# A change to a kernel

A Trainium2 kernel in Tile. Each change is traced through the code before it is run; then its result is given, and at the end why.

## The inputs

From the reference program:

~~~python
kernel_name = 'mk_cond_resid_d2_seqx_r8_66e575'
~~~

The reference program's inputs, by name, type and shape:

~~~text
x: float32 [8, 128, 512]
itok_B_0_15: int32 [8]
itok_Bx16_0_63: int32 [8, 16]
itok_B_207_1644: int32 [8]
L0_cond_weight: float32 [16, 512, 512]
L1_cond_Wq: float32 [4096, 512]
L1_cond_Wk: float32 [1024, 512]
L1_cond_Wv: float32 [1024, 512]
L1_cond_Wo: float32 [512, 4096]
L1_cond_q_norm_w: float32 [128]
L1_cond_k_norm_w: float32 [128]
L1_cond_k_cache: float32 [64, 32, 8, 128]
L1_cond_v_cache: float32 [64, 32, 8, 128]
~~~

## The kernel

This version passes the check below.

~~~python
import math
from contextlib import ExitStack
import numpy as np
import concourse.bass as bass
import concourse.tile as tile
from concourse import mybir
from concourse.masks import make_identity
from concourse._compat import with_exitstack
FP = mybir.dt.float32
I32 = mybir.dt.int32
AF = mybir.ActivationFunctionType
ALU = mybir.AluOpType
AX = mybir.AxisListType
PSUM = bass.MemoryType.PSUM
P = 128
B = 8
S = 128
HID = 512
KC = HID // P
D = 128
HQ, HK = 32, 8
REP = HQ // HK
PAGES, PSIZE, NPP = 64, 32, 16
L = NPP * PSIZE
LC = L // P
LA = L + S
Q4 = P // 4
NC = LA // P
QK = LA // 4
NADAPT = 16
G = 4
GK = HK // G
GQ = HQ // G
THETA = 10000.0
EPS = 1e-6
SCALE = 1.0 / float(np.sqrt(D))
FAR = 1e30
TWO_PI_1 = 6.28125
TWO_PI_2 = math.floor((2 * math.pi - TWO_PI_1) * 2**20) / 2**20
TWO_PI_3 = 2 * math.pi - TWO_PI_1 - TWO_PI_2
ROUND = 1.5 * 2**23
PI_BELOW = 3.1415925
@with_exitstack
def lora_then_paged_attention(
    ctx: ExitStack,
    tc: tile.TileContext,
    x: bass.AP,
    adapter_ids: bass.AP,
    block_table: bass.AP,
    seqlens: bass.AP,
    lora_w: bass.AP,
    wq: bass.AP,
    wk: bass.AP,
    wv: bass.AP,
    wo: bass.AP,
    q_norm_w: bass.AP,
    k_norm_w: bass.AP,
    k_cache: bass.AP,
    v_cache: bass.AP,
    inv_freq: bass.AP,
    out: bass.AP,
):
    nc = tc.nc
    H2 = D // 2
    GW = GK * D
    def pool(name, bufs=1, **kw):
        return ctx.enter_context(tc.tile_pool(name=name, bufs=bufs, **kw))
    const = pool("const")
    wts = pool("wts")
    stage = pool("stage", 3)
    facing = pool("facing", 2)
    lora = pool("lora")
    cache = pool("cache")
    values_p = pool("values", 2)
    news = pool("news", 3)
    work = pool("work")
    probs = pool("probs", 3)
    turned = pool("turned", 2)
    pts = pool("pts")
    small = pool("small", 2)
    xch = pool("xch", 3, space=bass.MemoryType.DRAM)
    ps_sc = pool("ps_sc", 2, space=PSUM)
    ps_mm = pool("ps_mm", 4, space=PSUM)
    ctx.enter_context(tc.manual_schedule())
    ids_i = const.tile([P, B], I32, name="ids_i")
    acc = [const.tile([P, HID], FP, name=f"acc_{b}") for b in range(B)]
    x1T = [const.tile([P, KC, S], FP, name=f"x1T_{b}") for b in range(B)]
    def load_x(b, eng=None):
        (eng or nc.sync).dma_start(out=acc[b], in_=x[b])
    load_x(0, nc.scalar)
    len_i = const.tile([P, B], I32, name="len_i")
    nc.scalar.dma_start(out=len_i, in_=seqlens.partition_broadcast(P))
    ivf = const.tile([P, H2], FP, name="ivf")
    nc.scalar.dma_start(out=ivf, in_=inv_freq.partition_broadcast(P))
    def weight_rows(kind, g, n, m=1):
        if kind == "kv":
            src = wk if n < 2 else wv
            lo = g * GW + (n % 2) * P
            return src[lo : lo + m * P, :]
        if kind in ("q0", "q1"):
            lo = (g * GQ + 4 * int(kind[1])) * D + n * P
            return wq[lo : lo + m * P, :]
        half = int(kind[1])
        lo = (g * GQ + 4 * half) * D
        return wo[n * P : (n + m) * P, lo : lo + 4 * D]
    raw = {}
    first = {}
    for kind, pl, tag in (("kv", turned, "tp"), ("lora", turned, "tp"), ("q0", pts, "pT")):
        t = pl.tile([P, 4, REP, QK], FP, tag=tag, name=f"raw_{kind}")
        first[kind] = t.rearrange("p a r k -> p (a r k)")[:, 0 : 4 * HID]
    t = wts.tile([P, 4, 4, 4, Q4], FP, tag="o1", name="raw_q1")
    first["q1"] = t.rearrange("p n b c j -> p (n b c j)")
    def load_first(kind, n, m, eng):
        eng.dma_start(
            out=first[kind][:, n * 512 : (n + m) * 512].rearrange("p (n i) -> p n i", n=m),
            in_=weight_rows(kind, 0, n, m).rearrange("(n p) i -> p n i", p=P),
        )
        for k in range(n, n + m):
            raw[kind, 0, k] = first[kind][:, k * 512 : (k + 1) * 512]
    lraw = {}
    def load_lora(b, dst):
        n = nc.values_load(
            adapter_ids.unsqueeze(0)[:, b : b + 1],
            engines=[mybir.EngineType.SP],
            min_val=0,
            max_val=NADAPT - 1,
            skip_runtime_bounds_check_because="an adapter's number is below the number of adapters",
        )
        lraw[b] = dst
        nc.sync.dma_start(
            out=dst.rearrange("p (j i) -> p j i", j=4),
            in_=lora_w[bass.ds(n, 1), :, :].rearrange("m (p j) i -> p (m j) i", j=4),
        )
    def lora_tile(b):
        t = lora.tile([P, 4, REP, QK], FP, tag="raw", name=f"lraw_{b}")
        return t.rearrange("p a r k -> p (a r k)")[:, 0 : 4 * HID]
    load_lora(0, first["lora"])
    load_first("kv", 0, 2, nc.sync)
    load_first("kv", 2, 2, nc.scalar)
    load_first("q0", 0, 4, nc.sync)
    load_x(1)
    load_lora(1, lora_tile(1))
    load_first("q1", 0, 4, nc.sync)
    load_x(2)
    for k in range(2):
        for n in range(4):
            t = (acc, x1T)[k][B - 4 + n]
            raw[f"o{k}", 0, n] = t if k == 0 else t.rearrange("p c s -> p (c s)")
            nc.sync.dma_start(out=raw[f"o{k}", 0, n], in_=weight_rows(f"o{k}", 0, n))
    nc.scalar.dma_start(out=ids_i, in_=adapter_ids.partition_broadcast(P))
    bt_i = work.tile([P, 4, S], I32, tag="oT0", name="bt_i")
    bt_i = bt_i.rearrange("p a s -> p (a s)")[:, 0 : 4 * B * LC].rearrange("p (c q) -> p c q", q=4)
    nc.scalar.dma_start(
        out=bt_i.rearrange("p c q -> p (c q)"),
        in_=block_table.rearrange("b n -> (b n)").partition_broadcast(P),
    )
    wn = const.tile([P, 2, D], FP, name="wn")
    par = const.tile([P, 1], I32, name="par")
    nc.gpsimd.iota(par, pattern=[[0, 1]], base=0, channel_multiplier=1)
    ident = const.tile([P, P], FP, name="ident")
    make_identity(nc, ident)
    inner = const.tile([P, 1], FP, name="inner")
    quad = const.tile([P, 1], FP, name="quad")
    for a in range(4):
        rows = slice(Q4 * a, Q4 * a + Q4)
        nc.gpsimd.iota(
            inner[rows, :],
            pattern=[[0, 1]],
            base=0,
            channel_multiplier=1,
            allow_small_or_imprecise_dtypes=True,
        )
        nc.gpsimd.memset(quad[rows, :], float(a))
    key_no = const.tile([P, 4, LC, Q4], FP, name="key_no")
    nc.gpsimd.iota(
        key_no,
        pattern=[[1, 4], [P, LC], [4, Q4]],
        base=0,
        channel_multiplier=0,
        allow_small_or_imprecise_dtypes=True,
    )
    mhalf = const.tile([P, GQ + GK], FP, name="mhalf")
    nc.gpsimd.memset(mhalf, -0.5)
    masks = [const.tile([P, 4, NC, Q4], FP, name=f"mask_{n}") for n in range(2)]
    for m in masks:
        nc.gpsimd.memset(m[:, :, LC, :], 0.0)
    nc.gpsimd.dma_start(out=wn[:, 1, :], in_=k_norm_w.partition_broadcast(P))
    nc.gpsimd.dma_start(out=wn[:, 0, :], in_=q_norm_w.partition_broadcast(P))
    lora_ix = const.tile([P, B], I32, name="lora_ix")
    lora_rows = lora_w.rearrange("m (p j) i -> (m p) (j i)", j=4)
    def gather_lora(b):
        lraw[b] = lora_tile(b)
        nc.gpsimd.indirect_dma_start(
            out=lraw[b],
            out_offset=None,
            in_=lora_rows,
            in_offset=bass.IndirectOffsetOnAxis(ap=lora_ix[:, b : b + 1], axis=0),
        )
    steps = [(g, b) for g in range(G) for b in range(B)]
    last = len(steps) - 1
    TR = 0.11
    turns_at = {}
    def at(i, s, early, f, n=4):
        turns_at.setdefault((i + s // 8, s % 8), []).append((early, n * TR, f))
    for i, (g, b) in enumerate(steps):
        if i == 0:
            at(i, 1, True, lambda: turn_x1(1))
            at(i, 3, False, lambda: turn_q(0, 1))
            at(i, 7, False, lambda: turn_q(1, 0))
            for n, h in enumerate((5, 6, 6, 7)):
                at(i, h, False, lambda n=n: turn_weights(("o0", 0, n)))
            for n, h in enumerate((7, 8, 9, 10)):
                at(i, h, False, lambda n=n: turn_weights(("o1", 0, n)))
        if i == last:
            at(i - 1, 6, False, lambda: turn_q(last, 0))
            at(i, 2, True, lambda: turn_q(last, 1))
        at(i, 2, True, lambda i=i: turn_k(i, 1), 1)
        if i < last:
            at(i, 6 if i else 7, False, lambda i=i: turn_k(i + 1, 0), 1)
        if g == 0 and b + 2 < B:
            at(i, 0, True, lambda b=b: turn_x(b + 2))
            for c in range(KC):
                at(i, c if i else c + 2, False, lambda b=b, c=c: turn_lora(b + 2, c))
            at(i, 8 if i else 9, True, lambda b=b: turn_x1(b + 2))
    for turns in turns_at.values():
        turns.sort(key=lambda t: not t[0])
    turns_of, turn_when, reads_at = [], {}, {}
    def read_at(slot, key):
        reads_at.setdefault(slot, []).append(key)
    for g in range(1, G):
        before = 8 * B * (g - 1)
        for k, kind in enumerate(("kv", "q0", "q1")):
            for n in range(4):
                turn_when[before + 9 + 5 * (4 * k + n) // 2] = len(turns_of)
                turns_of.append((kind, g, n))
                read_at(before + 8 * (B - 2) + (2, 4, 6)[k] + n, (kind, g, n))
        for n, slot in enumerate((39, 42, 45, 62, 64, 66, 68, 70)):
            key = (f"o{n // 4}", g, n % 4)
            turn_when[before + slot] = len(turns_of)
            turns_of.append(key)
            read_at(8 * (B * g + 1) + n - n // 4 * 2, key)
    loaded = [0]
    def load_next(eng=nc.scalar):
        if loaded[0] < len(turns_of):
            key = turns_of[loaded[0]]
            loaded[0] += 1
            t = stage.tile([P, 512], FP, tag="st", name="st_{}_{}_{}".format(*key))
            eng.dma_start(out=t, in_=weight_rows(*key))
            raw[key] = t
    val_ix = const.tile([P, G, B * LC], I32, name="val_ix")
    key_ix = const.tile([P, G, B * LC], I32, name="key_ix")
    rows_of = {}
    def row_parts():
        sel = const.tile([P, 3], FP, name="sel")
        for k in range(3):
            nc.vector.tensor_scalar(sel[:, k : k + 1], inner, 8.0 * (k + 1), None, ALU.is_ge)
        sk = const.tile([P, 1], FP, name="sk")
        nc.vector.scalar_tensor_tensor(
            out=sk, in0=inner, scalar=4.0, in1=quad, op0=ALU.mult, op1=ALU.add
        )
        for k in range(3):
            nc.vector.scalar_tensor_tensor(
                out=sk, in0=sel[:, k : k + 1], scalar=-32.0, in1=sk, op0=ALU.mult, op1=ALU.add
            )
        nc.vector.tensor_scalar(sk, sk, float(G), None, ALU.mult)
        sv = const.tile([P, 1], FP, name="sv")
        nc.vector.tensor_scalar(sv, inner, float(G), None, ALU.mult)
        temp = work.tile([P, 4, S], FP, tag="oT1", name="pages").rearrange("p h d -> p (h d)")
        bt_f = temp[:, 0 : 4 * B * LC].rearrange("p (c q) -> p c q", q=4)
        rows_of.update(sel=sel, sk=sk, sv=sv, bt_f=bt_f)
        for k, name in enumerate(("key", "step", "val")):
            rows_of[name] = temp[:, (4 + k) * B * LC : (5 + k) * B * LC]
    def row_numbers():
        sel, sk, sv, bt_f = (rows_of[n] for n in ("sel", "sk", "sv", "bt_f"))
        key, step, val = (rows_of[n] for n in ("key", "step", "val"))
        nc.vector.tensor_copy(bt_f, bt_i)
        for k in range(3):
            nc.gpsimd.tensor_tensor(step, bt_f[:, :, k + 1], bt_f[:, :, k], ALU.subtract)
            nc.gpsimd.tensor_scalar(step, step, sel[:, k : k + 1], 1.0, ALU.mult, ALU.mult)
            nc.gpsimd.tensor_tensor(key, key if k else bt_f[:, :, 0], step, ALU.add)
        nc.gpsimd.tensor_scalar(key, key, float(PSIZE * G), sk, ALU.mult, ALU.add)
        for r in range(4):
            rows = slice(32 * r, 32 * r + 32)
            nc.gpsimd.tensor_scalar(
                val[rows, :], bt_f[rows, :, r], float(PSIZE * G), sv[rows, :], ALU.mult, ALU.add
            )
    def row_tables(groups):
        for g in groups:
            nc.vector.tensor_scalar(key_ix[:, g, :], rows_of["key"], float(g), None, ALU.add)
            nc.vector.tensor_scalar(val_ix[:, g, :], rows_of["val"], float(g), None, ALU.add)
    CW = const.tile([P, 2, B, D], FP, name="CW")
    SW = const.tile([P, 2, B, D], FP, name="SW")
    len_f = const.tile([P, B], FP, name="len_f")
    rope = {}
    def table_set(func):
        nc.scalar.activation(rope["one"], rope["one"], func)
    rope["one"] = const.tile([P, 1], FP, name="one")
    nc.gpsimd.memset(rope["one"], 0.0)
    def rope_angles():
        nc.vector.tensor_copy(len_f, len_i)
        par_f = const.tile([P, 1], FP, name="par_f")
        nc.vector.tensor_copy(par_f, par)
        pos = const.tile([P, B], FP, name="pos")
        nc.vector.tensor_scalar(pos, len_f, par_f, None, ALU.add)
        def temp(tag):
            t = work.tile([P, 4, D], FP, tag=tag, name=f"rope_{tag}")
            return t.rearrange("p h (u d) -> p (h u) d", u=2)
        ang, turns, sin, cos = temp("q0"), temp("q1"), temp("tq0"), temp("sw")
        nc.vector.tensor_tensor(
            ang,
            pos.unsqueeze(2).to_broadcast([P, B, H2]),
            ivf.unsqueeze(1).to_broadcast([P, B, H2]),
            ALU.mult,
        )
        nc.vector.tensor_scalar(turns, ang, 1.0 / (2 * math.pi), ROUND, ALU.mult, ALU.add)
        nc.vector.tensor_scalar(turns, turns, ROUND, None, ALU.subtract)
        for part in (TWO_PI_1, TWO_PI_2, TWO_PI_3):
            nc.vector.scalar_tensor_tensor(
                out=ang, in0=turns, scalar=-part, in1=ang, op0=ALU.mult, op1=ALU.add
            )
        nc.vector.tensor_scalar(ang, ang, PI_BELOW, -PI_BELOW, ALU.min, ALU.max)
        nc.scalar.activation(sin, ang, AF.Sin)
        nc.scalar.activation(cos, ang, AF.Abs)
        rope["sin"], rope["cos"] = sin, cos
    def rope_cos():
        cos = rope["cos"]
        nc.vector.tensor_scalar(cos, cos, -1.0, math.pi / 2, ALU.mult, ALU.add)
        nc.scalar.activation(cos, cos, AF.Sin)
        table_set(AF.Exp)
    def rope_table(n):
        sin, cos = rope["sin"], rope["cos"]
        if n == 0:
            nc.vector.tensor_scalar(wn[:, 0, :], wn[:, 0, :], -SCALE, None, ALU.mult)
        w1 = wn[:, n, 0:H2].unsqueeze(1).to_broadcast([P, B, H2])
        w2 = wn[:, n, H2:D].unsqueeze(1).to_broadcast([P, B, H2])
        nc.vector.tensor_tensor(SW[:, n, :, H2:D], sin, w1, ALU.mult)
        nc.vector.scalar_tensor_tensor(
            out=SW[:, n, :, 0:H2], in0=sin, scalar=-1.0, in1=w2, op0=ALU.mult, op1=ALU.mult
        )
        nc.vector.tensor_tensor(CW[:, n, :, 0:H2], cos, w1, ALU.mult)
        nc.vector.tensor_tensor(CW[:, n, :, H2:D], cos, w2, ALU.mult)
    pending, later, to_write = [], [], []
    UNIT = 0.86
    def transposed(name, blocks, dsts, copy=None, spare=False):
        if spare:
            t = ps_sc.tile([P, 1024], FP, tag="sc", name=name)[:, 0:HID]
        else:
            t = ps_mm.tile([P, HID], FP, tag="mm", name=name)
        t = t.rearrange("p (c n) -> p c n", c=4)
        for j, blk in enumerate(blocks):
            nc.tensor.transpose(t[:, j, :], blk, ident)
        for dst, lo, n in dsts:
            (copy or nc.scalar.copy)(dst, t[:, lo : lo + n, :])
    def chunks(ap):
        return [ap[:, c * P : (c + 1) * P] for c in range(KC)]
    wT = {}
    def turn_weights(key, copy=nc.scalar.copy):
        kind, a, n = key
        if n == 0:
            wT[kind] = wts.tile([P, 4, 4, 4, Q4], FP, tag=kind, name=f"w_{kind}_{a}")
        t = ps_mm.tile([P, HID], FP, tag="mm", name="wt_{}_{}_{}".format(*key))
        rows = raw.pop(key)
        for c in range(KC):
            nc.tensor.transpose(t[:, c * P : (c + 1) * P], rows[:, c * P : (c + 1) * P], ident)
        copy(
            wT[kind][:, n, :, :, :].rearrange("p b c j -> p c b j"),
            t.rearrange("p (c b j) -> p c b j", c=4, b=4),
        )
    def weights_of(kind, c):
        return wT[kind].rearrange("p n b c j -> p (n b) c j")[:, :, c, :]
    w_dram = {}
    def send_weights(kind, a, n):
        t = facing.tile([P, 4, 4, Q4], FP, tag="tw", name=f"tw_{kind}_{a}_{n}")
        nc.vector.transpose(t, raw.pop((kind, a, n)).rearrange("p (c i a) -> p a c i", c=4, a=4))
        if n == 0:
            w_dram[kind, a] = xch.tile([4, 4, P, 4 * Q4], FP, tag=f"xw_{kind}", name=f"xw_{kind}_{a}")
        return lambda: nc.scalar.dma_start(
            out=w_dram[kind, a][n].rearrange("b (i a) x -> (b i) (a x)", a=4),
            in_=t.rearrange("p a c j -> p (a c j)"),
        )
    def receive_weights(kind, a, n):
        if n == 0:
            wT[kind] = wts.tile([P, 4, 4, 4, Q4], FP, tag=kind, name=f"w_{kind}_{a}")
        nc.scalar.dma_start(
            out=wT[kind][:, n, :, :, :].rearrange("p b c j -> p b (c j)"),
            in_=w_dram[kind, a][n].rearrange("b p x -> p b x"),
        )
    def turn_lora(b, c, copy=None, spare=False):
        if c == 0:
            wT["lora"] = lora.tile([P, KC, 4, P], FP, tag="wT", name=f"wT_{b}")
        rows = lraw[b].rearrange("p (j i) -> p j i", j=4)
        transposed(
            f"lw_{b}_{c}",
            [rows[:, j, c * P : (c + 1) * P] for j in range(4)],
            [(wT["lora"][:, c, :, :], 0, 4)],
            copy,
            spare,
        )
    def turn_x(b, copy=None):
        transposed(f"x_{b}", chunks(acc[b]), [(x1T[b], 0, 4)], copy)
    def turn_x1(b, copy=None):
        transposed(f"x1_{b}", chunks(acc[b]), [(x1T[b], 0, 4)], copy)
    def group(name, pieces, after, width=HID):
        y = [None]
        def piece(k, operands):
            if k == 0:
                if len(pending) > 1:
                    run(pending)
                y[0] = ps_mm.tile([P, HID], FP, tag="mm", name=name)[:, 0:width]
            lhsT, rhs = operands()
            nc.tensor.matmul(y[0], lhsT=lhsT, rhs=rhs, start=(k == 0), stop=(k == len(pieces) - 1))
            if k == len(pieces) - 1:
                after(y[0])
        return [(UNIT, lambda k=k, o=o: piece(k, o)) for k, o in enumerate(pieces)]
    def add_to_acc(b, store=False, half=None):
        cols = slice(0, HID) if half is None else slice(256 * half, 256 * half + 256)
        def after(y):
            def add():
                nc.vector.tensor_tensor(acc[b][:, cols], y, acc[b][:, cols], ALU.add)
                if store:
                    (nc.scalar if half else nc.sync).dma_start(
                        out=out[b][:, cols], in_=acc[b][:, cols]
                    )
            pending.append(add)
        return after
    def lora_y(b):
        def after(y):
            def add():
                a = acc[b].rearrange("s (p j) -> s j p", j=4)
                nc.vector.tensor_tensor(a, y.rearrange("s (j p) -> s j p", j=4), a, ALU.add)
            pending.append(add)
        return group(
            f"y_{b}",
            [
                lambda c=c: (x1T[b][:, c, :], wT["lora"][:, c, :, :].rearrange("k j p -> k (j p)"))
                for c in range(KC)
            ],
            after,
        )
    k_rows = k_cache.rearrange("n s (g h) d -> (n s g) (h d)", g=G)
    v_rows = v_cache.rearrange("n s (g h) d -> (n s g) (h d)", g=G)
    class Step:
        def __init__(self):
            self.kT, self.qT, self.q, self.pT, self.oT = {}, {}, {}, {}, {}
            self.scaled = set()
    st = [Step() for _ in steps]
    def gather(i, dst, src, rows, c):
        g, b = steps[i]
        at = b * LC + c
        nc.gpsimd.indirect_dma_start(
            out=dst[:, c, :],
            out_offset=None,
            in_=src,
            in_offset=bass.IndirectOffsetOnAxis(ap=rows[:, g, at : at + 1], axis=0),
        )
    def gather_k(i, c):
        s = st[i]
        if c == 0:
            s.kc = cache.tile([P, LC, GW], FP, tag="kc", name=f"kc_{i}")
        gather(i, s.kc, k_rows, key_ix, c)
    def gather_v(i, c):
        s = st[i]
        if c == 0:
            s.vc = values_p.tile([P, LC, GW], FP, tag="vc", name=f"vc_{i}")
        gather(i, s.vc, v_rows, val_ix, c)
    def make_mask(i):
        b = steps[i][1]
        nc.vector.tensor_scalar(
            masks[i % 2][:, :, 0:LC, :], key_no, len_f[:, b : b + 1], FAR, ALU.is_ge, ALU.mult
        )
    by_pe = {(0, 0), (0, 1), (1, 0), (last, 0), (last, 1)}
    def rotate(i, y, dst, ss, table, n, between=None):
        b = steps[i][1]
        heads = GK if table else 4
        t = y[:, 0 : heads * D].rearrange("p (h d) -> p h d", d=D)
        sq = work.tile([P, D], FP, tag="sq", name=f"sq_{i}_{table}")
        for h in range(heads):
            nc.scalar.activation(
                sq, t[:, h, :], AF.Square, scale=float(D) ** -0.5, accum_out=ss[:, h : h + 1]
            )
        sw = work.tile([P, 4, D], FP, tag="sw", name=f"sw_{i}_{table}")
        turned_order = i > 0 and (table == 1 or (i, n) in by_pe)
        cw = dst
        if turned_order and table:
            cw = sw[:, 2 : 2 + heads, :]
        elif turned_order:
            cw = work.tile([P, 4, D], FP, tag=f"tq{n}", name=f"cw_{i}_{n}")
        nc.vector.tensor_tensor(
            cw, t, CW[:, table, b, :].unsqueeze(1).to_broadcast([P, heads, D]), ALU.mult
        )
        for lo, hi in ((0, H2), (H2, 0)):
            nc.vector.tensor_tensor(
                sw[:, 0:heads, lo : lo + H2],
                t[:, :, hi : hi + H2],
                SW[:, table, b, lo : lo + H2].unsqueeze(1).to_broadcast([P, heads, H2]),
                ALU.mult,
            )
        if between:
            between()
        if turned_order:
            nc.gpsimd.tensor_tensor(
                dst.rearrange("p h (i a) -> p h a i", a=4),
                cw.rearrange("p h (a i) -> p h a i", a=4),
                sw[:, 0:heads, :].rearrange("p h (a i) -> p h a i", a=4),
                ALU.add,
            )
        else:
            nc.gpsimd.tensor_tensor(dst, cw, sw[:, 0:heads, :], ALU.add)
    def norm_scales(i, n, width):
        s = st[i]
        ss = s.ss[n]
        rs = small.tile([P, 6], FP, tag=f"rs{n}", name=f"rs_{i}_{n}")
        nc.gpsimd.tensor_scalar(ss[:, 0:width], ss[:, 0:width], EPS, 1.0, ALU.add, ALU.mult)
        nc.gpsimd.tensor_tensor(rs[:, 0:width], ss[:, 0:width], mhalf[:, 0:width], ALU.pow)
        def rest():
            for h in range(4):
                q = s.q[n][:, h, :]
                nc.scalar.activation(q, q, AF.Identity, scale=rs[:, h : h + 1])
            if n == 0:
                for j in range(GK):
                    nc.vector.tensor_scalar(
                        s.k[:, j, :], s.k[:, j, :], rs[:, 4 + j : 5 + j], None, ALU.mult
                    )
            s.scaled.add(n)
            if (i, n) not in by_pe:
                later.append(lambda: send_q(i, n))
        pending.append(rest)
    def project(i, what):
        g, b = steps[i]
        s = st[i]
        def after_kv(y):
            s.k = work.tile([P, GK, D], FP, tag="k", name=f"k_{i}")
            s.vn = news.tile([P, GW], FP, tag="vn", name=f"vn_{i}")
            s.ss = [
                small.tile([P, 6], FP, tag=f"ss{n}", name=f"ss_{i}_{n}") for n in range(2)
            ]
            def rest():
                nc.scalar.copy(s.vn, y[:, GW : 2 * GW])
                rotate(i, y, s.k, s.ss[0][:, 4:6], 1, 0)
            pending.append(rest)
        def after_q(n):
            def after(y):
                s.q[n] = work.tile([P, 4, D], FP, tag=f"q{n}", name=f"q_{i}_{n}")
                def rest():
                    rotate(
                        i,
                        y,
                        s.q[n],
                        s.ss[n][:, 0:4],
                        0,
                        n,
                        lambda: norm_scales(i, n, 6 if n == 0 else 4),
                    )
                pending.append(rest)
            return after
        after = after_kv if what == "kv" else after_q(int(what[1]))
        return group(
            f"pj_{i}_{what}",
            [lambda c=c: (x1T[b][:, c, :], weights_of(what, c)) for c in range(KC)],
            after,
        )
    def turn_kc(i, j, copy=None):
        s = st[i]
        s.kT[j] = work.tile([P, 4, NC, Q4], FP, tag=f"kT{j}", name=f"kT_{i}_{j}")
        t = ps_mm.tile([P, HID], FP, tag="mm", name=f"kct_{i}_{j}")
        t = t.rearrange("d (c a i) -> d c a i", c=LC, a=4)
        for c in range(LC):
            nc.tensor.transpose(
                t[:, c, :, :].rearrange("d a i -> d (a i)"), s.kc[:, c, j * D : (j + 1) * D], ident
            )
        (copy or nc.scalar.copy)(s.kT[j][:, :, 0:LC, :].rearrange("d a c i -> d c a i"), t)
    def turn_k(i, j, copy=None):
        s = st[i]
        t = ps_mm.tile([P, HID], FP, tag="mm", name=f"kt_{i}_{j}")
        t = t[:, 0:P].rearrange("d (i a) -> d i a", a=4)
        nc.tensor.transpose(t.rearrange("d i a -> d (i a)"), s.k[:, j, :], ident)
        (copy or nc.scalar.copy)(s.kT[j][:, :, LC, :].rearrange("d a i -> d i a"), t)
    def turn_q(i, n, copy=None):
        s = st[i]
        assert n in s.scaled
        s.qT[n] = work.tile([P, 4, 4, Q4], FP, tag=f"qT{n}", name=f"qT_{i}_{n}")
        t = ps_mm.tile([P, HID], FP, tag="mm", name=f"qt_{i}_{n}")
        for h in range(4):
            nc.tensor.transpose(t[:, h * S : (h + 1) * S], s.q[n][:, h, :], ident)
        (copy or nc.scalar.copy)(
            s.qT[n].rearrange("d b h q -> d h b q"), t.rearrange("d (h b q) -> d h b q", h=4, b=4)
        )
    to_read = []
    def send_k(i):
        s = st[i]
        tk = work.tile([P, 4, GK, LC * Q4], FP, tag="tk", name=f"tk_{i}")
        for j in range(GK):
            nc.vector.transpose(
                tk[:, :, j, :].rearrange("p a (c k) -> p a c k", c=LC),
                s.kc[:, :, j * D : (j + 1) * D].rearrange("p c (a d) -> p a c d", a=4),
            )
        s.xk = xch.tile([4, P, GK, LC * Q4], FP, tag="xk", name=f"xk_{i}")
        nc.sync.dma_start(
            out=s.xk.rearrange("b (i a) h x -> (b i) (a h x)", a=4),
            in_=tk.rearrange("p a h x -> p (a h x)"),
        )
    def receive_k(i, j):
        s = st[i]
        s.kT[j] = work.tile([P, 4, NC, Q4], FP, tag=f"kT{j}", name=f"kT_{i}_{j}")
        nc.sync.dma_start(
            out=s.kT[j][:, :, 0:LC, :].rearrange("d b c k -> d b (c k)"),
            in_=s.xk[:, :, j, :].rearrange("b d x -> d b x"),
        )
    def send_q(i, n):
        s = st[i]
        tq = work.tile([P, 4, 4, Q4], FP, tag=f"tq{n}", name=f"tq_{i}_{n}")
        nc.vector.transpose(tq, s.q[n].rearrange("p h (a d) -> p a h d", a=4))
        xq = xch.tile([4, P, 4, Q4], FP, tag=f"xq{n}", name=f"xq_{i}_{n}")
        nc.sync.dma_start(
            out=xq.rearrange("b (i a) h q -> (b i) (a h q)", a=4),
            in_=tq.rearrange("p a h q -> p (a h q)"),
        )
        def receive():
            s.qT[n] = work.tile([P, 4, 4, Q4], FP, tag=f"qT{n}", name=f"qT_{i}_{n}")
            nc.sync.dma_start(
                out=s.qT[n].rearrange("d b h q -> d b (h q)"),
                in_=xq.rearrange("b d h q -> d b (h q)"),
            )
        to_read.append((now[0], 0, receive))
    now = [0]
    def values(i, j, at_once=False):
        s = st[i]
        def operands(c):
            pT = s.pT[j].rearrange("p b r (c q) -> p c (b r) q", c=NC)
            v = s.vc[:, c, :] if c < LC else s.vn
            return v[:, j * D : (j + 1) * D], pT[:, c, :, :]
        def after(o):
            s.oT[j] = work.tile([P, REP, S], FP, tag=f"oT{j}", name=f"oT_{i}_{j}")
            def copy():
                nc.scalar.copy(s.oT[j].rearrange("p h s -> p (h s)"), o)
            if at_once:
                copy()
            else:
                pending.append(copy)
        return group(f"o_{i}_{j}", [lambda c=c: operands(c) for c in range(NC)], after)
    def output(i, half=None):
        g, b = steps[i]
        s = st[i]
        cols = slice(0, 16) if half is None else slice(8 * half, 8 * half + 8)
        return group(
            f"out_{i}",
            [
                lambda h=h: (s.oT[h // 4][:, h % 4, :], weights_of(f"o{h // 4}", h % 4)[:, cols, :])
                for h in range(GQ)
            ],
            add_to_acc(b, g == G - 1, half),
            HID if half is None else HID // 2,
        )
    class Unit:
        pass
    def turn_p(u, r):
        if r == 0:
            u.tp = turned.tile([P, 4, REP, QK], FP, tag="tp", name=f"tp_{u.i}_{u.j}")
        nc.vector.transpose(u.tp[:, :, r, :], u.p.pop(r).rearrange("q (a k) -> q a k", a=4))
    def turn_p_pe(u, r):
        if r == 0:
            u.pT = turned.tile([P, 4, REP, QK], FP, tag="tp", name=f"pT_{u.i}_{u.j}")
            st[u.i].pT[u.j] = u.pT
        t = ps_sc.tile([P, 1024], FP, tag="sc", name=f"pt_{u.i}_{r}")
        p = u.p.pop(r)
        for c in range(NC):
            nc.tensor.transpose(t[:, c * P : (c + 1) * P], p[:, c * P : (c + 1) * P], ident)
        nc.scalar.copy(
            u.pT[:, :, r, :].rearrange("p b (c q) -> p c b q", c=NC),
            t[:, 0:LA].rearrange("p (c b q) -> p c b q", c=NC, b=4),
        )
    def send(u):
        u.scr = xch.tile([4, P, REP * QK], FP, tag="xp", name=f"xp_{u.i}_{u.j}")
        nc.sync.dma_start(
            out=u.scr.rearrange("b (i a) x -> (b i) (a x)", a=4),
            in_=u.tp.rearrange("p a r k -> p (a r k)"),
        )
    def receive(u):
        pl, tag = (lora, "raw") if u.j and u.i >= B - 3 else (pts, "pT")
        pT = pl.tile([P, 4, REP, QK], FP, tag=tag, name=f"pT_{u.i}_{u.j}")
        nc.sync.dma_start(
            out=pT.rearrange("p b r k -> p b (r k)"), in_=u.scr.rearrange("b p x -> p b x")
        )
        st[u.i].pT[u.j] = pT
    def run(queue):
        calls = list(queue)
        queue.clear()
        for f in calls:
            f()
    both = [0]
    def either(dst, src):
        both[0] += 1
        if both[0] % 2:
            nc.scalar.copy(dst, src)
        else:
            nc.vector.tensor_copy(dst, src)
    def flush(pieces=()):
        for _, f in pieces:
            f()
        while pending:
            run(pending)
    on_act, on_vec = nc.scalar.copy, nc.vector.tensor_copy
    row_parts()
    table_set(AF.Sin)
    turn_x(0, on_act)
    for c in range(KC):
        turn_lora(0, c, on_act)
    for n in range(2):
        turn_weights(("kv", 0, n), on_act)
    row_numbers()
    rope_angles()
    row_tables((0,))
    for c in range(LC):
        gather_k(0, c)
    for c in range(LC):
        gather_v(0, c)
    rope_cos()
    for _, f in lora_y(0):
        f()
    for n in range(2, 4):
        turn_weights(("kv", 0, n), on_act)
    for n in range(4):
        turn_weights(("q0", 0, n), on_act)
    flush()
    turn_x1(0, on_vec)
    rope_table(1)
    rope_table(0)
    for n in range(2):
        turn_weights(("q1", 0, n), on_act)
    for what in ("kv", "q0"):
        for _, f in project(0, what):
            f()
        run(pending)
    for n in range(2, 4):
        turn_weights(("q1", 0, n), on_act)
    turn_x(1, on_act)
    for c in range(KC):
        turn_lora(1, c, on_act if c < 2 else on_vec, True)
    for j in range(GK):
        turn_kc(0, j, on_vec)
    run(pending)
    row_tables(range(1, G))
    nc.vector.scalar_tensor_tensor(
        out=lora_ix,
        in0=ids_i,
        scalar=float(HID // 4),
        in1=par.to_broadcast([P, B]),
        op0=ALU.mult,
        op1=ALU.add,
    )
    for c in range(LC):
        gather_k(1, c)
    gather_lora(2)
    for _, f in lora_y(1):
        f()
    for _ in range(3):
        load_next()
    turn_q(0, 0, on_act)
    turn_k(0, 0, on_act)
    run(pending)
    make_mask(0)
    prev = None
    for i, (g, b) in enumerate(steps):
        s = st[i]
        main = []
        if i == 0:
            main += project(0, "q1")
        early = i >= B - 2
        if i and not early:
            main += values(i - 1, 0)
        if i < last:
            main += project(i + 1, "kv") + project(i + 1, "q0")
        if early:
            main += values(i - 1, 0)
        if i == last:
            main += output(i - 2)
        if g == 0 and b + 2 < B and i:
            main += lora_y(b + 2)
        if i and not early:
            main += values(i - 1, 1)
        if i < last:
            main += project(i + 1, "q1")
        if early and i < last:
            main += values(i - 1, 1)
        if i == 0:
            main += lora_y(2)
        if i == last:
            pieces = output(i - 1)
            main += pieces[:3] + values(i - 1, 1, True) + pieces[3:]
        elif i and i != last - 1:
            main += output(i - 1)
        unit = None
        for h in range(8):
            j, r = h // 4, h % 4
            if r == 0:
                unit = Unit()
                unit.i, unit.j, unit.p = i, j, {}
                unit.mn, unit.sm, unit.rc = (
                    small.tile([P, REP], FP, tag=t, name=f"{t}_{i}_{j}") for t in ("mn", "sm", "rc")
                )
            sc = ps_sc.tile([P, 1024], FP, tag="sc", name=f"sc_{i}_{h}")
            for lo, hi in ((0, L), (L, LA)):
                nc.tensor.matmul(
                    sc[:, lo:hi],
                    lhsT=s.qT[j][:, r, :, :].rearrange("d h q -> d (h q)"),
                    rhs=s.kT[j].rearrange("d a c i -> d (a c i)")[:, lo:hi],
                    start=True,
                    stop=True,
                )
            p = probs.tile([P, LA], FP, tag="p", name=f"p_{i}_{h}")
            unit.p[r] = p
            one = slice(r, r + 1)
            nc.vector.tensor_tensor_reduce(
                out=p,
                in0=sc[:, 0:LA],
                in1=masks[i % 2].rearrange("p a c i -> p (a c i)"),
                scale=1.0,
                scalar=3.0e38,
                op0=ALU.add,
                op1=ALU.min,
                accum_out=unit.mn[:, one],
            )
            now[0] = 8 * i + h
            run(pending)
            turns = turns_at.pop((i, h), [])
            for early, _, f in turns:
                if early:
                    f()
            nc.scalar.activation(
                p, p, AF.Exp, bias=unit.mn[:, one], scale=-1.0, accum_out=unit.sm[:, one]
            )
            if prev is not None:
                u, pr = prev
                if u.i < last or u.j == 0:
                    turn_p(u, pr)
                if pr == REP - 1:
                    send(u)
                    to_read.append((8 * i + h, 1, lambda u=u: receive(u)))
            run(later)
            run(to_write)
            if 8 * i + h in turn_when:
                to_write.append(send_weights(*turns_of[turn_when[8 * i + h]]))
            for key in reads_at.get(8 * i + h, []):
                receive_weights(*key)
            due = [r for r in to_read if r[0] < 8 * i + h]
            to_read[:] = [r for r in to_read if r[0] == 8 * i + h]
            for _, _, f in sorted(due, key=lambda r: r[1]):
                f()
            if h == 0 and i:
                receive_k(i, 1)
            if h == (1 if i else 3) and i < last:
                send_k(i + 1)
            if h == 4 and i < last:
                receive_k(i + 1, 0)
            ahead = sum(c for k in range(h + 1, 8) for _, c, _ in turns_at.get((i, k), []))
            mine = sum(t[1] for t in turns)
            share = (sum(c for c, _ in main) + ahead + mine) / (8 - h) - mine
            took = 0.0
            while main and (h == 7 or took + main[0][0] / 2 <= share):
                cost, f = main.pop(0)
                f()
                took += cost
            for early, _, f in turns:
                if not early:
                    f()
            if i == last and h > 4:
                turn_p_pe(*prev)
            nc.vector.reciprocal(unit.rc[:, one], unit.sm[:, one])
            q = p
            if i == last and j == 1:
                unit.p[r] = probs.tile([P, LA], FP, tag="p", name=f"pk_{h}")
                p = p.rearrange("q (a c i) -> q a c i", a=4, c=NC)
                q = unit.p[r].rearrange("q (c i a) -> q a c i", a=4, c=NC)
            nc.gpsimd.tensor_scalar(q, p, unit.rc[:, one], 1.0, ALU.mult, ALU.mult)
            prev = (unit, r)
            if i < last:
                if i + 1 < last and h in ((3, 5) if i else (4, 5)):
                    c = 0 if h < 5 else 2
                    gather_k(i + 2, c)
                    gather_k(i + 2, c + 1)
                for c in {6: (0, 1), 7: (2, 3)}.get(h, ()) if i else (range(LC) if h == 7 else ()):
                    gather_v(i + 1, c)
                if h == 6:
                    pending.append(lambda i=i: make_mask(i + 1))
            if g == 0 and h == 6 and b + 3 < B:
                load_x(b + 3)
                gather_lora(b + 3)
            if 8 * i + h - 1 in turn_when:
                load_next()
    run(pending)
    halves = [output(last, half) for half in range(2)]
    both = halves[0][0:4] + halves[1][0:4]
    for part in (values(last, 0), both, values(last, 1), halves[0][4:], halves[1][4:]):
        for _, f in part:
            f()
        run(pending)
        if prev is not None:
            turn_p_pe(*prev)
            prev = None
_INS = [
    "x",
    "itok_B_0_15",
    "itok_Bx16_0_63",
    "itok_B_207_1644",
    "L0_cond_weight",
    "L1_cond_Wq",
    "L1_cond_Wk",
    "L1_cond_Wv",
    "L1_cond_Wo",
    "L1_cond_q_norm_w",
    "L1_cond_k_norm_w",
    "L1_cond_k_cache",
    "L1_cond_v_cache",
]
_OUT = ((B, S, HID), "float32")
def _inv_freq():
    e = np.arange(0, D, 2, dtype=np.float32) / np.float32(D)
    power = np.power(THETA, e.astype(np.float64)).astype(np.float32)
    return np.float32(1.0) / power
def kernel(**inputs):
    import concourse.bacc as bacc
    from concourse.bass_utils import run_bass_kernel_spmd
    nc = bacc.Bacc("TRN2", target_bir_lowering=False, num_devices=1)
    arrays = {f"in_{name}_dram": np.ascontiguousarray(inputs[name]) for name in _INS}
    arrays["in_inv_freq_dram"] = _inv_freq()
    args = [
        nc.dram_tensor(name, a.shape, mybir.dt.from_np(a.dtype), kind="ExternalInput").ap()
        for name, a in arrays.items()
    ]
    shape, dtype = _OUT
    args.append(
        nc.dram_tensor("out_0_dram", shape, mybir.dt.from_np(np.dtype(dtype)), kind="ExternalOutput").ap()
    )
    with tile.TileContext(nc) as tc:
        lora_then_paged_attention(tc, *args)
    r = run_bass_kernel_spmd(nc, [arrays], core_ids=[0])
    return r.results[0]["out_0_dram"]
~~~

## The check

Each version is built for the chip and then run in the instruction-level simulator with its race detector on. The run must end, and the outputs must be finite and agree with the reference within bounds. A version can fail by a data race, a semaphore race, a deadlock, NaN or inf, wrong values, a read of memory that it has not written, or a refusal by the build. The simulator fills memory that was never written with NaN and refuses most reads of bytes that still belong to an earlier tile. Tile gives a tile its slot at its first write; tiles of one tag take their slots in the order in which the code first writes them, while other ready work may be reordered; a deadlock over slots is found when the kernel is built.

## Change 1, to the kernel above

~~~diff
--- before.py
+++ after.py
@@ -88,10 +88,6 @@
     def load_x(b, eng=None):
         (eng or nc.sync).dma_start(out=acc[b], in_=x[b])
     load_x(0, nc.scalar)
-    len_i = const.tile([P, B], I32, name="len_i")
-    nc.scalar.dma_start(out=len_i, in_=seqlens.partition_broadcast(P))
-    ivf = const.tile([P, H2], FP, name="ivf")
-    nc.scalar.dma_start(out=ivf, in_=inv_freq.partition_broadcast(P))
     def weight_rows(kind, g, n, m=1):
         if kind == "kv":
             src = wk if n < 2 else wv
@@ -118,7 +114,7 @@
         for k in range(n, n + m):
             raw[kind, 0, k] = first[kind][:, k * 512 : (k + 1) * 512]
     lraw = {}
-    def load_lora(b, dst):
+    def load_lora(b, dst, parts=1):
         n = nc.values_load(
             adapter_ids.unsqueeze(0)[:, b : b + 1],
             engines=[mybir.EngineType.SP],
@@ -127,38 +123,46 @@
             skip_runtime_bounds_check_because="an adapter's number is below the number of adapters",
         )
         lraw[b] = dst
-        nc.sync.dma_start(
-            out=dst.rearrange("p (j i) -> p j i", j=4),
-            in_=lora_w[bass.ds(n, 1), :, :].rearrange("m (p j) i -> p (m j) i", j=4),
-        )
+        for k in range(parts):
+            js = slice(4 * k // parts, 4 * (k + 1) // parts)
+            nc.sync.dma_start(
+                out=dst.rearrange("p (j i) -> p j i", j=4)[:, js, :],
+                in_=lora_w[bass.ds(n, 1), :, :].rearrange("m (p j) i -> p (m j) i", j=4)[:, js, :],
+            )
     def lora_tile(b):
         t = lora.tile([P, 4, REP, QK], FP, tag="raw", name=f"lraw_{b}")
         return t.rearrange("p a r k -> p (a r k)")[:, 0 : 4 * HID]
-    load_lora(0, first["lora"])
+    load_first("kv", 2, 2, nc.scalar)
+    load_lora(0, first["lora"], 2)
     load_first("kv", 0, 2, nc.sync)
-    load_first("kv", 2, 2, nc.scalar)
     load_first("q0", 0, 4, nc.sync)
+    for n in (0, 2):
+        load_first("q1", n, 2, nc.sync)
     load_x(1)
     load_lora(1, lora_tile(1))
-    load_first("q1", 0, 4, nc.sync)
     load_x(2)
     for k in range(2):
         for n in range(4):
             t = (acc, x1T)[k][B - 4 + n]
             raw[f"o{k}", 0, n] = t if k == 0 else t.rearrange("p c s -> p (c s)")
             nc.sync.dma_start(out=raw[f"o{k}", 0, n], in_=weight_rows(f"o{k}", 0, n))
-    nc.scalar.dma_start(out=ids_i, in_=adapter_ids.partition_broadcast(P))
+    ident = const.tile([P, P], FP, name="ident")
+    make_identity(nc, ident)
     bt_i = work.tile([P, 4, S], I32, tag="oT0", name="bt_i")
     bt_i = bt_i.rearrange("p a s -> p (a s)")[:, 0 : 4 * B * LC].rearrange("p (c q) -> p c q", q=4)
-    nc.scalar.dma_start(
+    nc.gpsimd.dma_start(
         out=bt_i.rearrange("p c q -> p (c q)"),
         in_=block_table.rearrange("b n -> (b n)").partition_broadcast(P),
     )
+    len_i = const.tile([P, B], I32, name="len_i")
+    nc.gpsimd.dma_start(out=len_i, in_=seqlens.partition_broadcast(P))
+    ivf = const.tile([P, H2], FP, name="ivf")
+    nc.gpsimd.dma_start(out=ivf, in_=inv_freq.partition_broadcast(P))
     wn = const.tile([P, 2, D], FP, name="wn")
+    nc.gpsimd.dma_start(out=wn[:, 1, :], in_=k_norm_w.partition_broadcast(P))
+    nc.gpsimd.dma_start(out=wn[:, 0, :], in_=q_norm_w.partition_broadcast(P))
     par = const.tile([P, 1], I32, name="par")
     nc.gpsimd.iota(par, pattern=[[0, 1]], base=0, channel_multiplier=1)
-    ident = const.tile([P, P], FP, name="ident")
-    make_identity(nc, ident)
     inner = const.tile([P, 1], FP, name="inner")
     quad = const.tile([P, 1], FP, name="quad")
     for a in range(4):
@@ -184,8 +188,6 @@
     masks = [const.tile([P, 4, NC, Q4], FP, name=f"mask_{n}") for n in range(2)]
     for m in masks:
         nc.gpsimd.memset(m[:, :, LC, :], 0.0)
-    nc.gpsimd.dma_start(out=wn[:, 1, :], in_=k_norm_w.partition_broadcast(P))
-    nc.gpsimd.dma_start(out=wn[:, 0, :], in_=q_norm_w.partition_broadcast(P))
     lora_ix = const.tile([P, B], I32, name="lora_ix")
     lora_rows = lora_w.rearrange("m (p j) i -> (m p) (j i)", j=4)
     def gather_lora(b):
@@ -204,11 +206,8 @@
         turns_at.setdefault((i + s // 8, s % 8), []).append((early, n * TR, f))
     for i, (g, b) in enumerate(steps):
         if i == 0:
-            at(i, 1, True, lambda: turn_x1(1))
-            at(i, 3, False, lambda: turn_q(0, 1))
+            at(i, 2, False, lambda: turn_q(0, 1))
             at(i, 7, False, lambda: turn_q(1, 0))
-            for n, h in enumerate((5, 6, 6, 7)):
-                at(i, h, False, lambda n=n: turn_weights(("o0", 0, n)))
             for n, h in enumerate((7, 8, 9, 10)):
                 at(i, h, False, lambda n=n: turn_weights(("o1", 0, n)))
         if i == last:
@@ -238,7 +237,7 @@
             key = (f"o{n // 4}", g, n % 4)
             turn_when[before + slot] = len(turns_of)
             turns_of.append(key)
-            read_at(8 * (B * g + 1) + n - n // 4 * 2, key)
+            read_at(8 * (B * g + 1) + n - n // 4 * 3, key)
     loaded = [0]
     def load_next(eng=nc.scalar):
         if loaded[0] < len(turns_of):
@@ -356,7 +355,7 @@
     wT = {}
     def turn_weights(key, copy=nc.scalar.copy):
         kind, a, n = key
-        if n == 0:
+        if kind not in wT:
             wT[kind] = wts.tile([P, 4, 4, 4, Q4], FP, tag=kind, name=f"w_{kind}_{a}")
         t = ps_mm.tile([P, HID], FP, tag="mm", name="wt_{}_{}_{}".format(*key))
         rows = raw.pop(key)
@@ -396,6 +395,11 @@
             copy,
             spare,
         )
+    def turn_lora_row(b, j, copy):
+        if j == 0:
+            wT["lora"] = lora.tile([P, KC, 4, P], FP, tag="wT", name=f"wT_{b}")
+        rows = lraw[b].rearrange("p (j i) -> p j i", j=4)
+        transposed(f"lw_{b}_{j}", chunks(rows[:, j, :]), [(wT["lora"][:, :, j, :], 0, 4)], copy)
     def turn_x(b, copy=None):
         transposed(f"x_{b}", chunks(acc[b]), [(x1T[b], 0, 4)], copy)
     def turn_x1(b, copy=None):
@@ -505,7 +509,8 @@
                 ALU.add,
             )
         else:
-            nc.gpsimd.tensor_tensor(dst, cw, sw[:, 0:heads, :], ALU.add)
+            add = nc.gpsimd if i or table else nc.vector
+            add.tensor_tensor(dst, cw, sw[:, 0:heads, :], ALU.add)
     def norm_scales(i, n, width):
         s = st[i]
         ss = s.ss[n]
@@ -703,42 +708,53 @@
     row_parts()
     table_set(AF.Sin)
     turn_x(0, on_act)
-    for c in range(KC):
-        turn_lora(0, c, on_act)
+    turn_weights(("kv", 0, 2), on_act)
+    turn_weights(("kv", 0, 3), on_vec)
+    for j in range(4):
+        turn_lora_row(0, j, (on_act, on_vec)[j % 2])
     for n in range(2):
         turn_weights(("kv", 0, n), on_act)
+    nc.scalar.dma_start(out=ids_i, in_=adapter_ids.partition_broadcast(P))
     row_numbers()
-    rope_angles()
     row_tables((0,))
     for c in range(LC):
         gather_k(0, c)
+    rope_angles()
+    for _, f in lora_y(0):
+        f()
+    for n in range(2):
+        turn_weights(("q0", 0, n), on_act)
+    flush()
+    rope_cos()
+    for n in range(2, 4):
+        turn_weights(("q0", 0, n), on_act)
+    turn_x1(0, on_vec)
+    for n in range(2):
+        turn_weights(("q1", 0, n), on_act)
+    rope_table(1)
+    for _, f in project(0, "kv"):
+        f()
+    rope_table(0)
+    run(pending)
+    for _, f in project(0, "q0"):
+        f()
+    run(pending)
+    for j in range(GK):
+        turn_kc(0, j, on_vec)
+    for n in range(2, 4):
+        turn_weights(("q1", 0, n), on_act)
+    run(pending)
     for c in range(LC):
         gather_v(0, c)
-    rope_cos()
-    for _, f in lora_y(0):
+    for _, f in project(0, "q1"):
         f()
-    for n in range(2, 4):
-        turn_weights(("kv", 0, n), on_act)
-    for n in range(4):
-        turn_weights(("q0", 0, n), on_act)
-    flush()
-    turn_x1(0, on_vec)
-    rope_table(1)
-    rope_table(0)
-    for n in range(2):
-        turn_weights(("q1", 0, n), on_act)
-    for what in ("kv", "q0"):
-        for _, f in project(0, what):
-            f()
-        run(pending)
-    for n in range(2, 4):
-        turn_weights(("q1", 0, n), on_act)
-    turn_x(1, on_act)
+    turn_x(1, on_vec)
     for c in range(KC):
-        turn_lora(1, c, on_act if c < 2 else on_vec, True)
-    for j in range(GK):
-        turn_kc(0, j, on_vec)
-    run(pending)
+        turn_lora(1, c, on_vec if c % 2 else on_act, True)
+    turn_q(0, 0, on_act)
+    turn_k(0, 0, on_act)
+    for c in range(LC):
+        gather_k(1, c)
     row_tables(range(1, G))
     nc.vector.scalar_tensor_tensor(
         out=lora_ix,
@@ -748,15 +764,9 @@
         op0=ALU.mult,
         op1=ALU.add,
     )
-    for c in range(LC):
-        gather_k(1, c)
     gather_lora(2)
-    for _, f in lora_y(1):
-        f()
     for _ in range(3):
         load_next()
-    turn_q(0, 0, on_act)
-    turn_k(0, 0, on_act)
     run(pending)
     make_mask(0)
     prev = None
@@ -764,7 +774,14 @@
         s = st[i]
         main = []
         if i == 0:
-            main += project(0, "q1")
+            main += lora_y(1)
+            def second(n):
+                run(pending)
+                if n == 2:
+                    turn_x1(1)
+                turn_weights(("o0", 0, n))
+            main += [(4 * TR * (1 + n // 2), lambda n=n: second(n)) for n in range(3)]
+            main += [(4 * TR, lambda: turn_weights(("o0", 0, 3)))]
         early = i >= B - 2
         if i and not early:
             main += values(i - 1, 0)
~~~

### Trace

1. Hunks in diff order.
- `len_i`/`ivf` loads move from the scalar queue to the gpsimd queue.
- `load_lora` gets `parts`: adapter 0 arrives in two DMAs.
- Start-up loads reorder. `raw_q1` (wts tag `o1`) arrives in two DMAs. `bt_i` (work `oT0`) and `wn` move on the gpsimd queue, `ident` moves earlier, and `ids_i` loads later.
- In `turns_at`, `turn_x1(1)` and the four `o0` turns leave, and `turn_q(0, 1)` goes from slot 3 to 2.
- `o1` weight receives come one slot sooner.
- `turn_weights` allocates on `kind not in wT`.
- `turn_lora_row` is new (lora tag `wT`, ps_mm).
- The step-0 query add in `rotate` moves to the Vector engine.
- The prologue is reordered. `project(0, "q1")` enters it and `lora_y(1)` leaves it.
- Step 0's `main` starts with `lora_y(1)`, three `second(n)` calls and the fourth `o0` turn.

2. Split loads. For `parts=2`, `js` is 0:2, then 2:4. Both sides are [128, 2, 512], so all 2048 columns are written once. `load_first("q1", n, 2)` with n = 0, 2 fills columns 0:1024 and 1024:2048 and registers keys 0 to 3. In pool `turned`, tag `tp`, `raw_kv` is written first and `raw_lora` second, in its two slots. Nothing is left unwritten.

3. Moved small loads. `bt_i` is first read in `row_numbers`, `len_i`/`ivf` in `rope_angles`, and `wn` in `rope_table`. All follow in code, under the same names, int32 or fp32 with no cast. `ids_i` is read only by the `lora_ix` instruction, after its DMA. Tile derives waits from the tile accesses, so the queue does not matter.

4. Is the `kv` tile allocated once? First comes `turn_weights(("kv", 0, 2))`: `kv` is absent, so it is allocated. Then 3, 0 and 1 find it. `q0`, `q1`, `o0`, `o1` start at n=0. Later groups go through `receive_weights`, which still allocates on n==0, so no stale group tile is reused. `raw_q1` shares tag `o1` with `w_o1`: all four q1 rows are turned in the prologue, before `turn_weights(("o1", 0, 0))` at slot 7.

5. `turn_lora_row(0, j)`: `t[:, c, :]` is the transpose of `rows[:, j, cP:(c+1)P]`, copied to `wT[:, c, j, :]`. The old form put the same block at `wT[:, c, j, :]`. Shapes are [128, 4, 128] on both sides. The layout agrees for `lora_y(0)`.

6. Rope temporaries: `ang`, `turns`, `sin`, `cos` sit in tags q0, q1, tq0, sw with one slot each. `rotate` writes `sw_0_1` under tag sw. Could that come before the last read of `cos`? `project(0, "kv")` only appends its `rest`. `rope_table(0)` reads sin and cos, and only then does `run(pending)` write sw. `pending` was empty after `flush()`, so piece 0 triggers nothing. `rope_table(1)` precedes the kv rotation and `rope_table(0)` the q0 rotation. No cycle here.

7. Order of step 0's norm. The q0 run rotates and appends the norm's `rest`; `ss[0]` columns 4:6 came from kv and 0:4 from q0. The run after the last two q1 turns executes `rest`, setting `scaled={0}`. `turn_q(0, 0)` and `turn_k(0, 0)` follow it. `turn_kc(0, j)` comes earlier but needs only `kc` and fills chunks 0 to 3; chunk 4 is `turn_k`. `gather_k(1)` takes the single `kc` slot after both `turn_kc` calls. The new Vector add reads and writes fp32 SBUF only, which is legal.

8. PSUM around `project(0, "q1")`: its `y` is held until the later `run(pending)`. In between come `turn_x(1)`, `turn_q` and `turn_k` in ps_mm, each copied out at once; `turn_lora(1)` uses ps_sc. At most two of four slots are busy. That run rotates q1, and its norm runs at h=0, so `assert n in s.scaled` holds for `turn_q(0, 1)` at h=2, ahead of its h=4 use.

9. Deferred `lora_y(1)` looks `wT["lora"]` up at issue time, while `turn_lora(2, 0)` rebinds it at the end of h=2. Are all four pieces out by then? Main costs 3.44 + 2.20 + 13.76 = 19.40. Turns cost .44, 0, .99, .44, .44, .44, 0, .99, total 3.74.
- h=0: share 23.14/8 − .44 = 2.45, three pieces.
- h=1: share 20.12/7 = 2.87, the fourth piece, `second(0)`, `second(1)`, `second(2)` and the last o0 turn (2.62 + .22 = 2.84 fits).

So rebinding comes a whole slot later. `second(0)` runs the pending addition to `acc[1]`, then `second(2)` turns the updated `acc[1]`, before `project(1, "kv")`.

10. Remaining trips.
- h=2: share 1.85, two kv pieces.
- h=3: 2.43, kv ends and one q0 piece goes out.
- h=4: kv rotates, q0 ends (share 2.39).
- h=5: q0 rotates, three q1 pieces.
- h=6: `run(pending)` executes the norm, so `scaled` holds 0 for step 1. Share 2.645: q1's last piece and two of `lora_y(2)`.
- h=7: the rest drains, then `turn_q(1, 0)` asserts successfully.

`lora_y(2)` starts after `turn_lora(2, 3)` at h=5. Its addition is run at (1,0), before `turn_x1(2)` at (1,1). `k_0` is last read at h=2 and rewritten at h=4. `receive_k(1, 0)` at h=4 follows the last j=0 score at h=3 and `send_k(1)` at h=3.

11. Could held `y` tiles block ps_mm? In h=3 the kv `y` is pending, the q0 `y` is open, and `turn_lora` needs one: three of four. Slots come from those free, so a slot emptied by an earlier copy serves.

12. o0 raw rows live in `acc[4..7]`. All are turned by h=1 of step 0, while `load_x(4)` is issued in step 1. o1 rows in `x1T[4..7]` are turned by (1,2), before `turn_x(4)` in step 2.

13. Earlier o1 receives: n=4..7 now land at 8(8g+1) + 1..4. The old `w_o1` is last used by `output(8g-1)`, drained at h=7 of step 8g, so rebinding is later. The last send is made at 8·8g + 6 and written at the next slot; its read is at 8·8g + 12. The first is sent at 8·8g and read at 8·8g + 9. `output(8g)` comes after 22 pieces of step 8g+1, past the receives.

14. Weighing. No fault was found. The riskiest new access is the late lookup of `wT["lora"]` by `lora_y(1)`, closed by `main += lora_y(1)` at the head of `main` with shares issuing it by h=1, before the h=2 `turn_lora`. Next is the step-1 scale assertion, met at h=6. The forecast is that the version should pass.

Verdict before the run: it passes the check (chance of passing: 88 in 100).

### Result

The version passed the check. It also gave the right result on a Trainium2 chip.

## Why change 1 passed

A near version deadlocked:

~~~text
DeadlockException: Deadlock detected!
Tile sw_0_1_382 (needed by I-384, InstTensorTensor from kernel.py::499) is waiting for a slot of tag 'sw' of pool 'work' (bufs=1); all of that tag's slots are held by rope_sw_302.
Tile wt_q1_0_2_425 (needed by I-426, InstMatmult from kernel.py::366) is waiting for a slot of tag 'mm' of pool 'ps_mm' (bufs=4); all of that tag's slots are held by kct_0_0_412, kct_0_1_419, pj_0_kv_369, pj_0_q0_392.
If the tiles on a line above must be live at the same time, raise bufs= for their tag or give some of them another tag.
  line 947, in kernel: with tile.TileContext(nc) as tc:
~~~

From that version to this one:

~~~diff
--- before.py
+++ after.py
@@ -207,9 +207,6 @@
     for i, (g, b) in enumerate(steps):
         if i == 0:
-            at(i, 2, True, lambda: turn_x1(1))
             at(i, 2, False, lambda: turn_q(0, 1))
             at(i, 7, False, lambda: turn_q(1, 0))
-            for n, h in enumerate((5, 6, 6, 7)):
-                at(i, h, False, lambda n=n: turn_weights(("o0", 0, n)))
             for n, h in enumerate((7, 8, 9, 10)):
                 at(i, h, False, lambda n=n: turn_weights(("o1", 0, n)))
@@ -738,6 +735,6 @@
     for _, f in project(0, "kv"):
         f()
+    rope_table(0)
     run(pending)
-    rope_table(0)
     for _, f in project(0, "q0"):
         f()
@@ -779,4 +776,11 @@
         if i == 0:
             main += lora_y(1)
+            def second(n):
+                run(pending)
+                if n == 2:
+                    turn_x1(1)
+                turn_weights(("o0", 0, n))
+            main += [(4 * TR * (1 + n // 2), lambda n=n: second(n)) for n in range(3)]
+            main += [(4 * TR, lambda: turn_weights(("o0", 0, 3)))]
         early = i >= B - 2
         if i and not early:
~~~

The easiest place to break is the single slot of tag `sw` in pool `work`. `rope_angles` puts `cos` there with `temp("sw")`. `rotate` allocates `sw` under the same tag and writes it on the Vector engine. The slot is free only after the last read of `cos`, which is in `rope_table(0)`, also on the Vector engine. In this version `rope_table(0)` stands before the `run(pending)` that rotates step 0's keys, and `project(0, "kv")` has only queued that rotation.

The near version has the two lines the other way round. Its message says `sw_0_1_382`, needed by I-384, waits for the slot held by `rope_sw_302`. The reads that would free the slot come later on the same engine, so neither proceeds. The kernel enters `tc.manual_schedule()`, which keeps each engine to the written order; the message shows the slot wait.

The `ps_mm` line is likely a consequence. `pj_0_kv_369` and `pj_0_q0_392` await their rotations, and `kct_0_0_412` and `kct_0_1_419` await `on_vec` copies, all behind the stalled write. That leaves no slot for `wt_q1_0_2_425`. The kernel before the change was protected by calling `rope_table(1)` and `rope_table(0)` before either projection. The other two differing hunks act after this point, and no message names them.

The trace in hindsight. Step 6 decided it: it named the one-slot tag, the last read of `cos` and the order of `rope_table(0)` and `run(pending)`. Step 14 then ranked the lookup of `wT["lora"]` as the riskiest access, whereas the near run broke at `sw`. Step 8 is false in "At most two of four slots are busy": `pj_0_q1`, `x_1`, `qt_0_0` and `kt_0_0` are four `ps_mm` tiles, each held until its Vector or Scalar reader finishes, so up to four can be busy. Nothing there needs a fifth before those readers can run. The shares in steps 9 and 10 recount correctly: 19.40 and 3.74, with three pieces at h=0 and the fourth `o0` turn at 2.84 against 2.87. The result settles the doubts about slots, the late lookup and the earlier `o1` receives for this build. No step rested on unprinted lines.

To carry over. When start-up work is reordered around a tag with `bufs=1` under `tc.manual_schedule()`, find the last reader of the tile in the slot and check that it is issued before the next tile's first write on the same engine, counting queued closures at the point where they are run.
